# A change to a kernel

A Trainium2 kernel in raw Bass. Each change is traced through the code before it is run; then its result is given, and at the end why.

## The inputs

From the reference program:

~~~python
kernel_name = 'mk_flamingo_gated_d1_seqx_r4_bc7f53'
~~~

The reference program's inputs, by name, type and shape:

~~~text
x: float32 [64, 128, 256]
ctx_1024: float32 [64, 128, 256]
g_xattn: float32 [1]
g_ffn: float32 [1]
L0_xattn_Wq: float32 [256, 256]
L0_xattn_bq: float32 [256]
L0_xattn_Wk: float32 [256, 256]
L0_xattn_bk: float32 [256]
L0_xattn_Wv: float32 [256, 256]
L0_xattn_bv: float32 [256]
L0_xattn_Wo: float32 [256, 256]
L0_xattn_bo: float32 [256]
L0_ffn_w_g: float32 [8, 256]
L0_ffn_c_fc: float32 [8, 256, 1024]
L0_ffn_c_proj: float32 [8, 1024, 256]
~~~

## The kernel

This version passes the check below. Parts that the changes do not touch are left out, as marked.

~~~python
from contextlib import ExitStack
import concourse.bass as bass
from concourse import mybir
F32 = mybir.dt.float32
F32R = mybir.dt.float32r
F16 = mybir.dt.float16
BF16 = mybir.dt.bfloat16
I32 = mybir.dt.int32
ALU = mybir.AluOpType
ACT = mybir.ActivationFunctionType
AX = mybir.AxisListType.X
P = 128
B, S, D = 64, 128, 256
N = B * S
H, HD, W = 16, 16, 16
DC = D // P
GB = 4
GT = GB * S
NGROUP = B // GB
V4 = 4
QB = 32
KW = QB + W
SLOT = 64
# ... lines 24 to 42 left out
C_E8 = C_TOK + TOPK * B
C_PB = C_E8 + E
C_END = C_PB + ST + SPARE
def cnt(k, r, per=1):
    return k * (8 * per) + (r + 1) * per
def gcnt(k, r, per=1):
    return k * (2 * per) + (r // 4 + 1) * per
def build_kernel(nc, x, ctxT, gx, gf, wqT, bq, wkT, bk, wvT, bv, woP, bo, wgT, w1, w2, consts, out):
    ctx = ExitStack()
    with ctx:
        def sb(name, shape, dt=F32):
            return ctx.enter_context(nc.sbuf_tensor(name, shape, dt))
        def sem(name):
            return ctx.enter_context(nc.semaphore(name))
        xn_rows = nc.dram_tensor("xn_rows", [N + TRASH, D], F32, kind="Internal").ap()
        cst = sb("cst", [P, C_END])
        ident = cst[:, C_ID:C_ID + P]
        vmask = cst[:, C_VM:C_VM + V4]
        tok_id = cst[:, C_TOK:C_TOK + TOPK * B]
# ... lines 62 to 64 left out
        gates = sb("gates", [P, 2])
        gtanh = sb("gtanh", [P, 2])
        logits = sb("logits", [P, B, E])
        att = ctx.enter_context(ExitStack())
        def sa(name, shape, dt=F32):
            return att.enter_context(nc.sbuf_tensor(name, shape, dt))
        def pa(name, shape, dt=F32):
            return att.enter_context(nc.psum_tensor(name, shape, dt))
        ps_g = pa("ps_g", [P, 2, 512])
        ps_s = pa("ps_s", [P, 2, 512])
        ps_p = pa("ps_p", [P, 2, 512])
        ps_o = pa("ps_o", [P, 512])
# ... lines 77 to 89 stand in the diff
        c_hl = sa("c_hl", [P, 2, DC, GT], F32R)
        xn = sa("xn", [P, GB, D])
        xT_hl = sa("xT_hl", [P, 2, DC, GT], F32R)
        stat = sa("stat", [P, GB, 6])
        mv = sa("mv", [P, GB, 2])
        rstd = sa("rstd", [P, GB])
        xb = sa("xb", [P, 2, GB, D])
        q_hl = sa("q_hl", [P, 2, DC, GT], F16)
        qd = sa("qd", [P, 2, 2, DC, GT // QB, V4, QB], F16)
        kT = sa("kT", [P, 2, 2, DC, GB, KS], F16)
# ... lines 100 to 109 stand in the diff
        rstd2 = sa("rstd2", [P, 1])
        xn2 = sa("xn2", [P, 2, D])
        x2T = sa("x2T", [P, DC, P])
        var_e = sa("var_e", [P, GB])
        var_e2 = sa("var_e2", [P, 1])
        mhalf = sa("mhalf", [P, GB])
        eps_t = sa("eps_t", [P, GB])
        zrow = sa("zrow", [P, D])
        const_in, weights_in, bias_in = sem("const_in"), sem("weights_in"), sem("bias_in")
        init_dve, init_pool, init_act = sem("init_dve"), sem("init_pool"), sem("init_act")
        x_in = [sem(f"x_in{i}") for i in range(2)]
        c_in = [sem(f"c_in{i}") for i in range(2)]
        dve_ln = sem("dve_ln")
        xn_done, xT_ps, xT_hi, xT_lo = sem("xn_done"), sem("xT_ps"), sem("xT_hi"), sem("xT_lo")
        c_hi, c_lo, xb_done = sem("c_hi"), sem("c_lo"), sem("xb_done")
        q_ps, q_hi, q_lo, qd_done = sem("q_ps"), sem("q_hi"), sem("q_lo"), sem("qd_done")
        k_ps, k_hi, k_lo = sem("k_ps"), sem("k_hi"), sem("k_lo")
# ... lines 127 to 132 stand in the diff
        x2T_ps, x2T_done, lg_ps, lg_done = sem("x2T_ps"), sem("x2T_done"), sem("lg_ps"), sem("lg_done")
        x1_out = [sem(f"x1_out{i}") for i in range(2)]
        xn2_out = [sem(f"xn2_out{i}") for i in range(2)]
        zero_out = sem("zero_out")
        var_done, var2_done = sem("var_done"), sem("var2_done")
        rstd_done, rstd2_done = sem("rstd_done"), sem("rstd2_done")
        x_g = x.rearrange("(g b s) d -> g s b d", b=GB, s=S)
        c_g = ctxT.rearrange("(c p) (g t) -> g p c t", p=P, t=GT)
        def isint(k):
# ... lines 142 to 148 stand in the diff
            with eng.Fori(0, (NGROUP - 2) // 2) as k:
                for r in range(4, 12):
                    step(k, r)
            for r in range(4, 8 + LAGS):
                step((NGROUP - 2) // 2, r)
        def has_next(k, r):
            return not isint(k) or 8 * k + r < B - 4
        block = att.enter_context(nc.Block())
        @block.sync
        def _(sp):
            sp.dma_start(cst[:, :], consts).then_inc(const_in, 16)
            sp.dma_start(gates[:, 0:1], gx.rearrange("(a n) -> a n", a=1).broadcast_to([P, 1])).then_inc(bias_in, 16)
            sp.dma_start(gates[:, 1:2], gf.rearrange("(a n) -> a n", a=1).broadcast_to([P, 1])).then_inc(bias_in, 16)
# ... lines 162 to 168 stand in the diff
            sp.dma_start(cg[:, 0], c_g[0]).then_inc(c_in[0], 16)
            sp.dma_start(wo_sb[:, :, :], woP).then_inc(weights_in, 16)
            sp.dma_start(wg_sb[:, :, :], wgT.rearrange("(c p) e -> p c e", p=P)).then_inc(weights_in, 16)
            sp.dma_start(xg[:, 1], x_g[1]).then_inc(x_in[1], 16)
            sp.dma_start(cg[:, 1], c_g[1]).then_inc(c_in[1], 16)
            sp.wait_ge(init_pool, 1)
            for rows in (xn_rows, out):
                sp.dma_start(rows[N:N + TRASH, :].rearrange("(t p) d -> p t d", p=P),
                             zrow[:, :].unsqueeze(1).to_broadcast([P, STE, D])).then_inc(zero_out, 16)
            def shift_v(k, r):
                g = (r // 4) % 2
                sp.wait_ge(v_hi, gcnt(k, r))
                sp.wait_ge(v_lo, gcnt(k, r))
                sp.dma_start(vw[QB:P, g, 0], vw[0:P - QB, g, 1]).then_inc(v_shift[g], 16)
            sp.wait_ge(init_dve, 3)
            shift_v(0, 0)
            def step(k, r):
                g = (r // 4) % 2
                if r % 4 == 0 and (not isint(k) or 8 * k + r < B - 8):
# ... lines 188 to 194 left out
                if valid(k, r, 2):
                    b = r % 2
                    row = (8 * k + r - 2) * S
                    sp.wait_ge(x1_done, cnt(k, r - 2))
                    sp.dma_start(out[bass.ds(row, S), :], x1[:, b]).then_inc(x1_out[b], 16)
                    sp.wait_ge(xn2_done, cnt(k, r - 2))
# ... lines 201 to 204 left out
            for b in range(2):
                sp.wait_ge(x1_out[b], 16 * (B // 2))
                sp.wait_ge(xn2_out[b], 16 * (B // 2))
            sp.wait_ge(zero_out, 32)
            for g in range(2):
                sp.wait_ge(x_in[g], 16 * 8)
                sp.wait_ge(c_in[g], 16 * 8)
        @block.gpsimd
        def _(pool):
            pool.memset(zrow[:, :], 0.0).then_inc(init_pool, 1)
            pool.memset(mhalf[:, :], -0.5)
# ... lines 216 to 222 stand in the diff
                g = (r // 4) % 2
                pool.wait_ge(c_hi, gcnt(k, r))
                pool.tensor_tensor(c_hl[:, 1], cg[:, g], c_hl[:, 0].bitcast(F32), ALU.subtract).then_inc(c_lo, 1)
            def add_xb(k, r):
                g = (r // 4) % 2
                pool.wait_ge(x_in[g], 16 * (k + r // 8 + 1))
                pool.tensor_tensor(xb[:, g], xg[:, g], gbo[:, :].unsqueeze(1).to_broadcast([P, GB, D]), ALU.add).then_inc(xb_done, 1)
            def rstd_in(k, r):
                pool.wait_ge(dve_ln, gcnt(k, r, 2))
                pool.tensor_tensor(var_e[:, :], mv[:, :, 1], eps_t[:, :], ALU.add).then_inc(var_done, 1)
                pool.wait_ge(var_done, gcnt(k, r))
# ... lines 234 to 238 left out
            def step(k, r):
                if valid(k, r, 2):
                    pool.wait_ge(st2_done, cnt(k, r - 2, 2))
                    pool.tensor_tensor(var_e2[:, :], mv2[:, 1:2], eps_t[:, 0:1], ALU.add).then_inc(var2_done, 1)
                    pool.wait_ge(var2_done, cnt(k, r - 2))
                    pool.tensor_tensor(rstd2[:, :], var_e2[:, :], mhalf[:, 0:1], ALU.pow).then_inc(rstd2_done, 1)
                if has_next(k, r):
                    if r % 4 == 0:
                        split_c(k, r + 4)
                    if r % 4 == 2:
                        if not isint(k) or r >= 4:
                            pool.wait_ge(x1_done, cnt(k, r - 3))
                        add_xb(k, r + 4)
                if r % 4 == 3 and has_next(k, r) and (not isint(k) or 8 * k + r < B - 8):
                    rstd_in(k, r + 5)
            schedule(pool, step)
        @block.scalar
        def _(act):
            act.wait_ge(bias_in, 16 * 6)
# ... lines 258 to 264 stand in the diff
                if not isint(k) or r >= 4:
                    act.wait_ge(v_ps, gcnt(k, r - 4))
                act.activation(c_hl[:, 0], cg[:, g], ACT.Copy).then_inc(c_hi, 1)
            def prep(k, r, part):
                g = (r // 4) % 2
                if part == 0:
                    act.wait_ge(xT_ps, gcnt(k, r))
                    act.activation(xT_hl[:, 0], ps_g[:, :, :], ACT.Copy).then_inc(xT_hi, 1)
                if part == 1:
                    act.wait_ge(q_ps, gcnt(k, r))
                    if not isint(k) or r >= 4:
                        act.wait_ge(qd_done, gcnt(k, r - 4))
                    for c in range(DC):
                        i = act.activation(q_hl[:, 0, c], ps_g[:, c], ACT.Identity, bias=bqk[:, 0, c:c + 1])
                    i.then_inc(q_hi, 1)
                if part == 2:
                    act.wait_ge(k_ps, gcnt(k, r))
                    if k_first(k, r):
                        act.wait_ge(init_dve, 3)
                    for c in range(DC):
# ... lines 285 to 287 left out
                if part == 3:
                    act.wait_ge(v_ps, gcnt(k, r))
                    act.activation(vw[:, g, 1, 0], ps_g[:, :, :].rearrange("p a (b d) -> p (a b) d", d=D), ACT.Copy).then_inc(v_hi, 1)
            def k_first(k, r):
                return isint(k) and k == 0 and r < 8
            ctx_hi(0, 0)
            for part in range(4):
                prep(0, 0, part)
            def step(k, r):
                if r % 4 == 0 and has_next(k, r):
                    ctx_hi(k, r + 4)
                if valid(k, r, 0):
                    act.wait_ge(s_sub, cnt(k, r))
                    win = es[:, r % 2, :, SLOT - KW:SLOT]
                    act.activation(win, win, ACT.Exp, scale=HD ** -0.5).then_inc(e_done, 1)
                if has_next(k, r):
# ... lines 304 to 316 stand in the diff
            def prep(k, r, part):
                g = (r // 4) % 2
                if part == 0:
                    pe.wait_ge(xn_done, gcnt(k, r))
                    if not isint(k) or r >= 4:
                        pe.wait_ge(v_hi, gcnt(k, r - 4))
                        pe.wait_ge(v_lo, gcnt(k, r - 4))
                    for c in range(DC):
                        for b in range(GB):
                            i = pe.transpose(ps_g[:, c, b * P:(b + 1) * P], xn[:, b, c * P:(c + 1) * P], ident)
                    i.then_inc(xT_ps, 1)
                if part in (1, 2):
# ... lines 329 to 336 left out
                        pe.wait_ge(q_lo, gcnt(k, r))
                    for co in range(DC):
                        n = 0
                        for ci in range(DC):
                            for a, b in ((0, 0), (0, 1), (1, 0)):
                                i = pe.matmul(ps_g[:, co], w_hl[:, part - 1, a, ci, co * P:(co + 1) * P], src[:, b, ci],
                                              start=(n == 0), stop=(n == 3 * DC - 1))
                                n += 1
                    i.then_inc(q_ps if part == 1 else k_ps, 1)
                if part == 3:
                    pe.wait_ge(k_hi, gcnt(k, r))
# ... lines 348 to 365 stand in the diff
                g, b = (r // 4) % 2, r % 4
                if b == 0:
                    pe.wait_ge(qd_done, gcnt(k, r))
# ... lines 369 to 375 stand in the diff
                    rows = slice(64 * half, 64 * half + 64)
                    bank = ps_s[:, half].rearrange("p (n s) -> p n s", s=SLOT)
                    pe.matmul(bank[:, :, 0:KW], identb[:, :], bandb[:, :].rearrange("p (n s) -> p n s", s=SLOT)[:, :, 0:KW],
                              start=True, stop=False)
                    for par in range(2):
                        for c in range(DC):
                            for j in range(2):
                                qb = 2 * j + par
                                for a, w in ((0, 0), (0, 1), (1, 0)):
                                    blk = b * 4 + qb
                                    i = pe.matmul(bank[:, par * 4 + c * 2 + j, 0:KW], qd[rows, g, a, c, blk].rearrange("p v s -> p (v s)"),
                                                  kT[rows, g, w, c, b, qb * QB:qb * QB + KW],
                                                  start=False, stop=(par == 1 and c == 1 and j == 1 and a == 1))
                i.then_inc(s_ps, 1)
            def turn_p(k, r):
                pe.wait_ge(e_done, cnt(k, r))
                if not isint(k) or r >= 1:
                    pe.wait_ge(o_done, cnt(k, r - 1))
# ... lines 394 to 402 stand in the diff
            def heads_out(k, r):
# ... lines 404 to 430 stand in the diff
                    i = pe.transpose(ps_m[:, D + c * P:D + (c + 1) * P], xn2[:, r % 2, c * P:(c + 1) * P], ident)
# ... lines 432 to 439 stand in the diff
                    i = pe.matmul(ps_s[:, 0, SLOT - E:SLOT], x2T[:, c], wg_sb[:, c], start=(c == 0), stop=(c == DC - 1))
                i.then_inc(lg_ps, 1)
            def step(k, r):
                if valid(k, r, 0):
                    scores(k, r)
                if valid(k, r, 1):
                    pe.wait_ge(o_done, cnt(k, r - 1))
                    if valid(k, r, 2):
                        pe.wait_ge(oT_done, cnt(k, r - 2))
                if has_next(k, r):
                    prep(k, r + 4, r % 4)
                if valid(k, r, 1):
                    turn_o(k, r - 1)
                if valid(k, r, 2):
                    pe.wait_ge(xn2_done, cnt(k, r - 2))
                    turn_x2(k, r - 2)
                if valid(k, r, 0):
                    turn_p(k, r)
                if valid(k, r, 1):
                    project_o(k, r - 1)
                if valid(k, r, 2):
                    route(k, r - 2)
                if valid(k, r, 0):
                    heads_out(k, r)
# ... lines 464 to 480 stand in the diff
                for b in range(GB):
                    i = dve.bn_stats(stat[:, b], xg[:, g, b])
                i.then_inc(dve_ln, 1)
            def aggregate_in(k, r):
                for b in range(GB):
                    i = dve.bn_aggr(mv[:, b], stat[:, b])
                i.then_inc(dve_ln, 1)
            def norm_out(k, r):
                g = (r // 4) % 2
                dve.wait_ge(rstd_done, gcnt(k, r))
                if not isint(k) or r >= 4:
                    dve.wait_ge(xT_ps, gcnt(k, r - 4))
                for b in range(GB):
                    i = dve.tensor_scalar(xn[:, b], xg[:, g, b], mv[:, b, 0:1], rstd[:, b:b + 1], ALU.subtract, ALU.mult)
                i.then_inc(xn_done, 1)
            def heads_of_q(k, r):
                g = (r // 4) % 2
                dve.wait_ge(q_lo, gcnt(k, r))
                for v in range(V4):
                    i = dve.tensor_scalar(qd[:, g, :, :, :, v].rearrange("p a c n s -> p (a c n) s"), q_hl[:, :, :, :].rearrange("p a c (n s) -> p (a c n) s", s=QB),
                                          vmask[:, v:v + 1], None, ALU.mult)
                i.then_inc(qd_done, 1)
            def prep(k, r, part):
                g = (r // 4) % 2
                if part == 0:
                    dve.wait_ge(xT_hi, gcnt(k, r))
                    dve.tensor_tensor(xT_hl[:, 1], ps_g[:, :, :], xT_hl[:, 0].bitcast(F32), ALU.subtract).then_inc(xT_lo, 1)
                if part == 1:
                    dve.wait_ge(q_hi, gcnt(k, r))
                    for c in range(DC):
                        i = dve.scalar_tensor_tensor(out=q_hl[:, 1, c], in0=ps_g[:, c], scalar=bqk[:, 0, c:c + 1], in1=q_hl[:, 0, c],
                                                     op0=ALU.add, op1=ALU.subtract)
                    i.then_inc(q_lo, 1)
                if part == 2:
                    dve.wait_ge(k_hi, gcnt(k, r))
                    for c in range(DC):
                        i = dve.scalar_tensor_tensor(out=kT[:, g, 1, c, :, KPAD:KS], in0=ps_g[:, c].rearrange("p (b s) -> p b s", b=GB),
                                                     scalar=bqk[:, 1, c:c + 1], in1=kT[:, g, 0, c, :, KPAD:KS],
                                                     op0=ALU.add, op1=ALU.subtract)
                    i.then_inc(k_lo, 1)
                if part == 3:
                    dve.wait_ge(v_hi, gcnt(k, r))
# ... lines 523 to 528 stand in the diff
            for part in range(4):
                prep(0, 0, part)
                if part == 1:
                    heads_of_q(0, 0)
            norm_in(0, 4)
            dve.wait_ge(dve_ln, 3)
            aggregate_in(0, 4)
            def soft(k, r):
                sc = ps_s[:, :, :].rearrange("p a (n s) -> p (a n) s", s=SLOT)[:, :, 0:KW]
                dve.wait_ge(s_ps, cnt(k, r))
# ... lines 539 to 566 stand in the diff
                dve.wait_ge(y_ps, cnt(k, r))
                dve.wait_ge(xb_done, gcnt(k, r))
                if not isint(k) or r >= 2:
# ... lines 570 to 575 stand in the diff
                dve.bn_aggr(mv2[:, :], stat2[:, :]).then_inc(st2_done, 1)
            def norm2(k, r):
                b = r % 2
                dve.wait_ge(rstd2_done, cnt(k, r))
                if not isint(k) or r >= 2:
                    dve.wait_ge(xn2_out[b], 16 * (4 * k + r // 2))
                    dve.wait_ge(x2T_ps, cnt(k, r - 2))
                dve.tensor_scalar(xn2[:, b], x1[:, b], mv2[:, 0:1], rstd2[:, 0:1], ALU.subtract, ALU.mult).then_inc(xn2_done, 1)
            def keep_logits(k, r):
                dve.wait_ge(lg_ps, cnt(k, r))
                dve.tensor_copy(logits[:, bass.ds(8 * k + r, 1)].rearrange("p a e -> p (a e)"), ps_s[:, 0, SLOT - E:SLOT]).then_inc(lg_done, 1)
            def step(k, r):
# ... lines 588 to 597 stand in the diff
                if r % 4 == 0 and has_next(k, r):
                    norm_out(k, r + 4)
                if valid(k, r, 0):
# ... lines 601 to 610 stand in the diff
                    dve.wait_ge(dve_ln, gcnt(k, r + 5, 2) - 1)
                if valid(k, r, 0):
                    low_p(k, r)
                if ahead:
# ... lines 615 to 620 stand in the diff
        route_and_experts(nc, ctx, cst, gtanh, logits, xn_rows, w1, w2, out)
def route_and_experts(nc, ctx, cst, gtanh, logits, xn_rows, w1, w2, out):
    def sb(name, shape, dt=F32):
        return ctx.enter_context(nc.sbuf_tensor(name, shape, dt))
    def sem(name):
        return ctx.enter_context(nc.semaphore(name))
    ident = cst[:, C_ID:C_ID + P]
    KT = TOPK * B
    idx_all = sb("idx_all", [P, ST + SPARE], I32)
    p_all = sb("p_all", [P, ST + SPARE])
    w_raw = sb("we_raw", [P, 2, DC * F])
    w_hl = sb("we_hl", [P, 2, 2, 2, DC * F], F32R)
    NPIECE = 8
    PIECE = 2 * DC * F // NPIECE
    raw_in, w_hi, w_lo = sem("raw_in"), sem("w_hi"), sem("w_lo")
    w1_e = w1.rearrange("e (c p) f -> e p c f", p=P)
    w2_e = w2.rearrange("e (c p) d -> e p c d", p=P)
    def load_weights(sp, e):
        sp.dma_start(w_raw[:, 0].rearrange("p (c f) -> p c f", c=DC), w1_e[e]).then_inc(raw_in, 16)
# ... lines 640 to 642 left out
    def split_hi(act, buf, n):
        return act.activation(piece(w_hl[:, buf, 0], n), piece(w_raw[:, :], n), ACT.Copy)
    def split_lo(eng, buf, n):
        return eng.tensor_tensor(piece(w_hl[:, buf, 1], n), piece(w_raw[:, :], n), piece(w_hl[:, buf, 0], n).bitcast(F32), ALU.subtract)
    with ExitStack() as rt:
        def sr(name, shape, dt=F32):
            return rt.enter_context(nc.sbuf_tensor(name, shape, dt))
        oh = sr("oh", [P, TOPK, B, E])
        lg2 = sr("lg2", [P, B, E])
        tmp = sr("tmp", [P, B, E])
        top = sr("top", [P, TOPK, B])
        eid = sr("eid", [P, TOPK, B])
        io8 = sr("io8", [P, E])
        dlt, ex, den, inv = sr("dlt", [P, B]), sr("ex", [P, B]), sr("den", [P, B]), sr("inv", [P, B])
        prob = sr("prob", [P, TOPK, B])
# ... lines 658 to 671 left out
        seq, exp_done, sums_ps = sem("seq"), sem("exp_done"), sem("sums_ps")
        hot_done, hot_used, table_ps = sem("hot_done"), sem("hot_used"), sem("table_ps")
        dlt_done = sem("dlt_done")
        def bc(ap):
            return ap.unsqueeze(2).to_broadcast([P, B, E])
# ... lines 677 to 693 left out
        def _(dve):
# ... lines 695 to 699 left out
            iota = cst[:, C_E8:C_E8 + E].unsqueeze(1).to_broadcast([P, B, E])
            then(dve.tensor_scalar(io8[:, :], cst[:, C_E8:C_E8 + E], float(E), None, ALU.add))
            src = logits[:, :, :]
            for k in range(TOPK):
                then(dve.tensor_reduce(top[:, k], src, AX, ALU.max))
                then(dve.tensor_tensor(tmp[:, :, :], src, bc(top[:, k]), ALU.is_equal))
                then(dve.scalar_tensor_tensor(out=tmp[:, :, :], in0=tmp[:, :, :], scalar=-float(E),
                                              in1=io8[:, :].unsqueeze(1).to_broadcast([P, B, E]), op0=ALU.mult, op1=ALU.add))
                then(dve.tensor_reduce(eid[:, k], tmp[:, :, :], AX, ALU.min))
                then(dve.tensor_tensor(oh[:, k], iota, bc(eid[:, k]), ALU.is_equal))
                if k == 0:
                    then(dve.scalar_tensor_tensor(out=lg2[:, :, :], in0=oh[:, 0], scalar=-3.0e38, in1=src, op0=ALU.mult, op1=ALU.add))
                    src = lg2[:, :, :]
            dve.tensor_tensor(dlt[:, :], top[:, 1], top[:, 0], ALU.subtract).then_inc(dlt_done, 1)
            dve.wait_ge(exp_done, 1)
            then(dve.tensor_scalar(den[:, :], ex[:, :], 1.0, None, ALU.add))
            then(dve.reciprocal(inv[:, :], den[:, :]))
            then(dve.tensor_scalar(prob[:, 0], inv[:, :], gtanh[:, 1:2], None, ALU.mult))
            then(dve.tensor_tensor(prob[:, 1], prob[:, 0], ex[:, :], ALU.mult))
# ... lines 719 to 722 left out
            while d < KT:
                b = sc[n % 2]
                dve.tensor_copy(b[:, 0:d], a[:, 0:d])
                then(dve.tensor_tensor(b[:, d:KT], a[:, d:KT], a[:, 0:KT - d], ALU.add))
                a, d, n = b, 2 * d, n + 1
            b = sc[n % 2]
            then(dve.tensor_tensor(b[:, :, :], a[:, :, :], tot[:, :, :], ALU.subtract))
            flat = b[:, :, :].rearrange("p t e -> p (t e)")
            then(dve.tensor_tensor(flat, ps_pre[:, :, :].rearrange("p a b -> p (a b)"), flat, ALU.add))
            then(dve.tensor_tensor(b[:, :, :], b[:, :, :], oh[:, :, :, :].rearrange("p k t e -> p (k t) e"), ALU.mult))
            then(dve.tensor_reduce(rank[:, :], b[:, :, :], AX, ALU.add))
            then(dve.tensor_scalar(valid_t[:, :], rank[:, :], float(CAP), None, ALU.is_lt))
            then(dve.scalar_tensor_tensor(out=slot_f[:, :], in0=eid[:, :, :].rearrange("p k t -> p (k t)"), scalar=float(CAP), in1=rank[:, :],
                                          op0=ALU.mult, op1=ALU.add))
# ... lines 737 to 741 left out
            then(dve.scalar_tensor_tensor(out=hi_f[:, :], in0=hi_f[:, :], scalar=1.0, in1=valid_t[:, :], op0=ALU.add, op1=ALU.mult))
            dve.tensor_scalar(hi_f[:, :], hi_f[:, :], -1.0, None, ALU.add)
            dve.tensor_tensor(tokv[:, :], cst[:, C_TOK:C_TOK + KT], rank[:, :], ALU.subtract)
            then(dve.tensor_tensor(pval[:, :], prob[:, :, :].rearrange("p k t -> p (k t)"), valid_t[:, :], ALU.mult))
            def hot(t, j):
                dve.tensor_scalar(at_row[:, j], cst[:, C_I128:C_I128 + P], lo_f[:, bass.ds(t, 1)], None, ALU.is_equal)
                dve.tensor_scalar(at_col[:, j, 0:ST], cst[:, C_I160:C_I160 + ST], hi_f[:, bass.ds(t, 1)], tokv[:, bass.ds(t, 1)],
                                  ALU.is_equal, ALU.mult)
                dve.tensor_scalar(at_col[:, j, ST:2 * ST], cst[:, C_I160:C_I160 + ST], hi_f[:, bass.ds(t, 1)], pval[:, bass.ds(t, 1)],
                                  ALU.is_equal, ALU.mult).then_inc(hot_done, 1)
# ... lines 752 to 760 left out
            dve.tensor_tensor(idx_all[:, 0:ST], ps_tab[:, 0:ST], cst[:, C_PB:C_PB + ST], ALU.add)
            dve.tensor_copy(idx_all[:, ST:ST + SPARE], cst[:, C_PB + ST:C_PB + ST + SPARE])
        @block.tensor
        def _(pe):
            pe.wait_ge(dlt_done, 1)
            for k in range(TOPK):
                rows = oh[:, k].rearrange("p t e -> p (t e)")
                pe.matmul(ps_pre[:, k], cst[:, C_TRI:C_TRI + P], rows, start=True, stop=True)
                i = pe.matmul(ps_tot[:, k], cst[:, C_ONE:C_ONE + P], rows, start=True, stop=True)
# ... lines 770 to 784 left out
    rows_in = sb("rows_in", [P, 2, SUB, D])
    xT = sb("xe_T", [P, 2, 2, DC, MT], F32R)
# ... lines 787 to 790 left out
    y_sb = sb("y_sb", [P, 2, SUB, D])
    ps_x = ctx.enter_context(nc.psum_tensor("pe_x", [P, DC, 512], F32))
# ... lines 793 to 795 left out
    staged, gate_done = sem("staged"), sem("gate_done")
    g_in = [sem(f"g_in{i}") for i in range(2)]
    xe_ps, xe_hi, xe_lo = sem("xe_ps"), sem("xe_hi"), sem("xe_lo")
    h_ps, relu_done, sq_done, h_hi, h_lo, g2_done = sem("h_ps"), sem("relu_done"), sem("sq_done"), sem("h_hi"), sem("h_lo"), sem("g2_done")
    ye_ps, ye_sb, y_out = sem("ye_ps"), sem("ye_sb"), sem("y_out")
# ... lines 801 to 816 left out
    def _(pool):
        def gate(k, r, n):
            pool.wait_ge(gate_done, k * GATES + (5 * r + n + 1))
            pool.tensor_tensor(gate_t[:, 0:1], ident[:, 0:1], ident[:, 0:1], ALU.add).then_inc(gate_done, 1)
# ... lines 821 to 829 left out
        def scatter(k, r):
            for s in range(SUB):
# ... lines 832 to 835 left out
                pool.indirect_dma_start(out, bass.IndirectOffsetOnAxis(ap=idx_st[:, r % RM, s:s + 1], axis=0),
                                        y_sb[:, r % 2, s], None, compute_op=ALU.add).then_inc(y_out, 16)
        pool.tensor_tensor(gate_t[:, 0:1], ident[:, 0:1], ident[:, 0:1], ALU.add).then_inc(gate_done, 1)
# ... lines 839 to 855 left out
    def _(act):
        def x_hi(k, r):
            act.wait_ge(xe_ps, X0 + mc(k, r))
            act.activation(xT[:, r % 2, 0], ps_x[:, :, :], ACT.Copy).then_inc(xe_hi, 1)
        def evac(k, r):
            for s in range(SUB):
# ... lines 862 to 865 left out
                act.activation(y_sb[:, r % 2, s], ps_y[:, s, 0:D], ACT.Copy, scale=p_st[:, r, s:s + 1]).then_inc(ye_sb, 1)
        act.activation(gate_t[:, 2:3], ident[:, 0:1], ACT.Copy).then_inc(ye_sb, X0)
# ... lines 868 to 895 left out
    def _(pe):
        def turn(k, r):
# ... lines 898 to 901 left out
            for c in range(DC):
# ... lines 903 to 905 left out
        def first_layer(k, r, f):
# ... lines 907 to 916 left out
            for c in range(DC):
                for w, a in ((0, 0), (0, 1), (1, 0)):
                    i = pe.matmul(ps_h[:, f % 2], w_hl[:, e, w, 0, c * F + f * P:c * F + (f + 1) * P], xT[:, r % 2, a, c],
                                  start=(n == 0), stop=(n == 3 * DC - 1))
                    n += 1
            i.then_inc(h_ps, 1)
        def second_layer(k, r, f):
# ... lines 924 to 926 left out
            for s in range(SUB):
# ... lines 928 to 931 left out
                for a, w in ((0, 0), (0, 1), (1, 0)):
                    i = pe.matmul(ps_y[:, s, 0:D], h_hl[:, f % HR, a, s * P:(s + 1) * P], w_hl[:, e, w, 1, f * D:(f + 1) * D],
# ... lines 934 to 939 left out
        turn(0, 0)
        with pe.Fori(0, E // 2) as k:
            for r in range(RM):
                for f in range(FC):
                    first_layer(k, r, f)
                    if f == 4:
                        turn(k, r + 1)
# ... lines 947 to 952 left out
    def _(dve):
# ... lines 954 to 956 left out
        def x_lo(k, r):
            dve.wait_ge(xe_hi, mc(k, r))
            dve.tensor_tensor(xT[:, r % 2, 1], ps_x[:, :, :], xT[:, r % 2, 0].bitcast(F32), ALU.subtract).then_inc(xe_lo, 1)
# ... lines 960 to 962 left out
        with dve.Fori(0, E // 2) as k:
            for r in range(RM):
                for f in range(FC):
                    n = r * FC + f
                    dve.wait_ge(relu_done, nch(k, r, f))
                    dve.tensor_tensor(sq_sb[:, f % 2], r_sb[:, f % 2], r_sb[:, f % 2], ALU.mult).then_inc(sq_done, 1)
                    dve.wait_ge(sq_done, nch(k, r, f))
                    dve.wait_ge(h_hi, nch(k, r, f))
                    dve.tensor_tensor(h_hl[:, f % HR, 1], sq_sb[:, f % 2], h_hl[:, f % HR, 0].bitcast(F32), ALU.subtract).then_inc(h_lo, 1)
# ... lines 972 to 975 left out
def pack_constants():
# ... lines 977 to 980 left out
    q = p % QB
    for half_block in range(8):
        par, j = half_block // 4, half_block % 2
        qb = 2 * j + par
        k = np.arange(KW)
# ... lines 986 to 988 left out
        c[:, C_BAND + half_block * SLOT:C_BAND + half_block * SLOT + KW] = np.where(ok, 0.0, NEG)
    c[:, C_VM:C_VM + V4] = ((p[:, None] % 64) // 16) == np.arange(V4)[None]
# ... lines 991 to 994 left out
    c[:, C_TOK:C_TOK + TOPK * B] = (np.arange(TOPK * B)[None] % B) * S + p[:, None] - N
# ... lines 996 to 998 left out
def kernel(x, ctx_1024, g_xattn, g_ffn, L0_xattn_Wq, L0_xattn_bq, L0_xattn_Wk, L0_xattn_bk, L0_xattn_Wv, L0_xattn_bv,
           L0_xattn_Wo, L0_xattn_bo, L0_ffn_w_g, L0_ffn_c_fc, L0_ffn_c_proj):
# ... lines 1001 to 1003 left out
    def lay(a, *steps):
        a = np.asarray(a)
        for kind, how in steps:
            a = a.reshape(how) if kind == "reshape" else a.transpose(how)
        return np.ascontiguousarray(a)
    arrays = {
        "x": lay(x, ("reshape", (N, D))),
        "ctxT": lay(ctx_1024, ("reshape", (N, D)), ("turn", (1, 0))),
        "gx": lay(g_xattn),
        "gf": lay(g_ffn),
        "wqT": lay(L0_xattn_Wq, ("turn", (1, 0))),
        "bq": lay(L0_xattn_bq, ("reshape", (DC, P)), ("turn", (1, 0))),
# ... lines 1016 to 1023 stand in the diff
        "w2": lay(L0_ffn_c_proj),
        "consts": pack_constants(),
    }
    nc = bacc.Bacc("TRN2", target_bir_lowering=False, num_devices=1)
    args = [nc.dram_tensor(f"in_{n}", a.shape, mybir.dt.from_np(a.dtype), kind="ExternalInput").ap() for n, a in arrays.items()]
    args.append(nc.dram_tensor("out_rows", (N + TRASH, D), F32, kind="ExternalOutput").ap())
    build_kernel(nc, *args)
    r = run_bass_kernel_spmd(nc, [{f"in_{n}": a for n, a in arrays.items()}], core_ids=[0])
    return r.results[0]["out_rows"][:N].reshape(B, S, D)
~~~

## The check

Each version is built for the chip and then run in the instruction-level simulator with its race detector on. The run must end, and the outputs must be finite and agree with the reference within bounds. A version can fail by a data race, a semaphore race, a deadlock, NaN or inf, wrong values, a read of memory that it has not written, or a refusal by the build. The simulator fills memory that was never written with NaN and refuses most reads of bytes that still belong to an earlier tile.

## Change 1, to the kernel above

~~~diff
--- before.py
+++ after.py
@@ -77,13 +77,11 @@
         ps_m = pa("ps_m", [P, 512])
         w_raw = sa("w_raw", [P, 3, DC, D])
         w_hl = sa("w_hl", [P, 3, 2, DC, D], F32R)
-        wo_sb = sa("wo_sb", [64, V4, D])
+        wo_sb = sa("wo_sb", [P, 2, D])
         wg_sb = sa("wg_sb", [P, DC, E])
         bqk = sa("bqk", [P, 2, DC])
-        bv_raw = sa("bv_raw", [1, D])
-        bv_hl = sa("bv_hl", [1, 2, D], F32R)
-        one_h = sa("one_h", [P, 1], F16)
-        one_r = sa("one_r", [1, P], F32R)
+        bv_raw = sa("bv_raw", [P, 2])
+        bv_rows = sa("bv_rows", [P, 2, P])
         gbo = sa("gbo", [P, D])
         xg = sa("xg", [P, 2, GB, D])
         cg = sa("cg", [P, 2, DC, GT])
@@ -100,10 +98,11 @@
         vw = sa("vw", [P, 2, 2, 2, GB, D], F16)
         mx = sa("mx", [P, 16])
         es = sa("es", [P, 2, 16, SLOT])
-        rinv = sa("rinv", [P, 2, 8])
+        esum = sa("esum", [P, 16])
+        rinv = sa("rinv", [P, 2, 2, 4])
         pT = sa("pT", [P, 2, 8, P], F16)
         osb = sa("osb", [P, 16, HD])
-        oT = sa("oT", [64, V4, 4, QB])
+        oT = sa("oT", [P, 2, 4, QB])
         x1 = sa("x1", [P, 2, D])
         stat2 = sa("stat2", [P, 6])
         mv2 = sa("mv2", [P, 2])
@@ -127,6 +126,7 @@
         v_ps, v_hi, v_lo = sem("v_ps"), sem("v_hi"), sem("v_lo")
         v_shift = [sem(f"v_shift{i}") for i in range(2)]
         s_ps, mx_done, s_sub, e_done = sem("s_ps"), sem("mx_done"), sem("s_sub"), sem("e_done")
+        sum_done, bv_ps = sem("sum_done"), sem("bv_ps")
         pT_ps, pT_hi, pT_lo, rinv_done = sem("pT_ps"), sem("pT_hi"), sem("pT_lo"), sem("rinv_done")
         o_ps, o_done, oT_ps, oT_done = sem("o_ps"), sem("o_done"), sem("oT_ps"), sem("oT_done")
         y_ps, x1_done, st2_done, xn2_done = sem("y_ps"), sem("x1_done"), sem("st2_done"), sem("xn2_done")
@@ -142,7 +142,7 @@
             return isinstance(k, int)
         def valid(k, r, lag):
             return not isint(k) or (8 * k + r - lag >= 0 and 8 * k + r - lag < B)
-        LAGS = 3
+        LAGS = 2
         def schedule(eng, step):
             for r in range(4):
                 step(0, r)
@@ -162,7 +162,7 @@
             sp.dma_start(gbo[:, :], bo.rearrange("(a n) -> a n", a=1).broadcast_to([P, D])).then_inc(bias_in, 16)
             sp.dma_start(bqk[:, 0, :], bq).then_inc(bias_in, 16)
             sp.dma_start(bqk[:, 1, :], bk).then_inc(bias_in, 16)
-            sp.dma_start(bv_raw[:, :], bv.rearrange("(a n) -> a n", a=1)).then_inc(bias_in, 16)
+            sp.dma_start(bv_raw[:, :], bv).then_inc(bias_in, 16)
             sp.dma_start(xg[:, 0], x_g[0]).then_inc(x_in[0], 16)
             for n, w in enumerate((wqT, wkT, wvT)):
                 sp.dma_start(w_raw[:, n], w.rearrange("(c p) n -> p c n", p=P)).then_inc(weights_in, 16)
@@ -216,7 +216,7 @@
             pool.memset(eps_t[:, :], EPS)
             pool.memset(es[:, :, :, :], 0.0).then_inc(init_pool, 1)
             pool.wait_ge(init_act, 1)
-            pool.wait_ge(bias_in, 16 * 6)
+            pool.wait_ge(init_dve, 4)
             pool.tensor_scalar(gbo[:, :], gbo[:, :], gtanh[:, 0:1], None, ALU.mult).then_inc(init_pool, 1)
             pool.wait_ge(init_pool, 3)
             def split_c(k, r):
@@ -258,7 +258,6 @@
             act.activation(gtanh[:, :], gates[:, :], ACT.Tanh).then_inc(init_act, 1)
             act.wait_ge(weights_in, 16 * 5)
             act.activation(w_hl[:, :, 0], w_raw[:, :], ACT.Copy).then_inc(init_act, 1)
-            act.activation(bv_hl[:, 0], bv_raw[:, :], ACT.Copy).then_inc(init_act, 1)
             def ctx_hi(k, r):
                 g = (r // 4) % 2
                 act.wait_ge(c_in[g], 16 * (k + r // 8 + 1))
@@ -304,13 +303,17 @@
                     prep(k, r + 4, r % 4)
                 if valid(k, r, 1):
                     act.wait_ge(oT_ps, cnt(k, r - 1))
-                    act.activation(oT[:, :, :, :], ps_o[0:64, :].rearrange("p (q v s) -> p v q s", q=4, v=V4), ACT.Copy).then_inc(oT_done, 1)
+                    for half in range(2):
+                        i = act.activation(oT[64 * half:64 * half + 64], ps_o[0:64, :].rearrange("p (q v s) -> p v q s", q=4, v=V4)[:, 2 * half:2 * half + 2],
+                                           ACT.Copy)
+                    i.then_inc(oT_done, 1)
                 if valid(k, r, 2):
                     act.wait_ge(x2T_ps, cnt(k, r - 2))
                     act.activation(x2T[:, :, :], ps_m[:, D:2 * D].rearrange("p (c n) -> p c n", c=DC), ACT.Copy).then_inc(x2T_done, 1)
                 if valid(k, r, 0):
-                    act.wait_ge(pT_ps, cnt(k, r))
-                    act.activation(pT[:, 0], ps_p[:, :, :].rearrange("p a (b n) -> p (a b) n", n=P), ACT.Copy).then_inc(pT_hi, 1)
+                    for h in range(2):
+                        act.wait_ge(pT_ps, cnt(k, r, 2) - 1 + h)
+                        act.activation(pT[:, 0, 4 * h:4 * h + 4], ps_p[:, h].rearrange("p (b n) -> p b n", n=P), ACT.Copy).then_inc(pT_hi, 1)
             schedule(act, step)
         @block.tensor
         def _(pe):
@@ -348,18 +351,19 @@
                     pe.wait_ge(k_lo, gcnt(k, r))
                     for b in range(GB):
                         dst = ps_g[:, b // 2, (b % 2) * D:(b % 2 + 1) * D]
-                        for hl in range(2):
-                            pe.matmul(dst, one_r[:, :], bv_hl[:, hl], start=(hl == 0), stop=False)
                         n = 0
                         for ci in range(DC):
                             for a, w in ((0, 0), (0, 1), (1, 0)):
                                 i = pe.matmul(dst, c_hl[:, a, ci, b * P:(b + 1) * P], w_hl[:, 2, w, ci],
-                                              start=False, stop=(n == 3 * DC - 1))
+                                              start=(n == 0), stop=(n == 3 * DC - 1))
                                 n += 1
                     i.then_inc(v_ps, 1)
             pe.wait_ge(const_in, 16)
-            pe.wait_ge(init_act, 3)
+            pe.wait_ge(init_act, 2)
             pe.wait_ge(init_dve, 3)
+            for i in range(2):
+                m = pe.matmul(ps_m[:, 0:D], bv_rows[:, i], wo_sb[:, i], start=(i == 0), stop=(i == 1))
+            m.then_inc(bv_ps, 1)
             for part in range(4):
                 prep(0, 0, part)
             def scores(k, r):
@@ -369,7 +373,7 @@
                     pe.wait_ge(k_hi, gcnt(k, r))
                     pe.wait_ge(k_lo, gcnt(k, r))
                 if not isint(k) or r >= 1:
-                    pe.wait_ge(rinv_done, cnt(k, r - 1))
+                    pe.wait_ge(s_sub, cnt(k, r - 1))
                 if not isint(k) or r >= 3:
                     pe.wait_ge(lg_done, cnt(k, r - 3))
                 for half in range(2):
@@ -394,9 +398,10 @@
                 for n in range(8):
                     i = pe.transpose(ps_p[:, n // 4, (n % 4) * P:(n % 4 + 1) * P],
                                      es[:, r % 2, 2 * n:2 * n + 2].rearrange("p a s -> p (a s)"), ident)
-                i.then_inc(pT_ps, 1)
+                    if n % 4 == 3:
+                        i.then_inc(pT_ps, 1)
             def turn_o(k, r):
-                o = osb[:, :, :].rearrange("p (j a h c) d -> p j a (h c d)", j=2, h=2, a=2)
+                o = osb[:, :, :].rearrange("p (j a c h) d -> p j a (c h d)", j=2, h=2, a=2)
                 for qb in range(4):
                     i = pe.transpose(ps_o[0:64, qb * P:(qb + 1) * P], o[:, qb // 2, qb % 2], ident)
                 i.then_inc(oT_ps, 1)
@@ -404,27 +409,26 @@
                 g, b = (r // 4) % 2, r % 4
                 if b == 0:
                     pe.wait_ge(v_shift[g], 16 * (k + r // 8 + 1))
-                pe.wait_ge(pT_hi, cnt(k, r))
-                pe.wait_ge(pT_lo, cnt(k, r))
-                for j in range(2):
-                    rows = slice(64 * j, 64 * j + 64)
-                    for n in range(8):
-                        half, par, c = n // 4, (n // 2) % 2, n % 2
-                        d0 = c * P + half * 64
-                        m = par * 4 + half * 2 + c
-                        for a, w in ((0, 0), (0, 1), (1, 0)):
-                            pe.matmul(ps_p[:, j, m * 64:(m + 1) * 64], pT[rows, a, n], vw[rows, g, par, w, b, d0:d0 + 64],
-                                      start=(a == 0 and w == 0), stop=(a == 1))
-                        for a in range(2):
-                            i = pe.matmul(ps_s[:, j, m * SLOT + KW:m * SLOT + KW + 1], pT[rows, a, n], one_h[rows, :],
-                                          start=(a == 0), stop=(a == 1))
+                for half in range(2):
+                    pe.wait_ge(pT_hi, cnt(k, r, 2) - 1 + half)
+                    pe.wait_ge(pT_lo, cnt(k, r, 2) - 1 + half)
+                    for j in range(2):
+                        rows = slice(64 * j, 64 * j + 64)
+                        for par in range(2):
+                            for c in range(DC):
+                                n = half * 4 + par * 2 + c
+                                d0 = c * P + half * 64
+                                m = j * 4 + par * 2 + c
+                                for a, w in ((0, 0), (0, 1), (1, 0)):
+                                    i = pe.matmul(ps_p[:, half, m * 64:(m + 1) * 64], pT[rows, a, n], vw[rows, g, par, w, b, d0:d0 + 64],
+                                                  start=(a == 0 and w == 0), stop=(a == 1))
                 i.then_inc(o_ps, 1)
             def project_o(k, r):
                 pe.wait_ge(oT_done, cnt(k, r))
                 if not isint(k) or r >= 1:
                     pe.wait_ge(x2T_done, cnt(k, r - 1))
-                for v in range(V4):
-                    i = pe.matmul(ps_m[:, 0:D], oT[:, v].rearrange("p q s -> p (q s)"), wo_sb[:, v], start=(v == 0), stop=(v == V4 - 1))
+                for v in range(2):
+                    i = pe.matmul(ps_m[:, 0:D], oT[:, v].rearrange("p q s -> p (q s)"), wo_sb[:, v], start=(v == 0), stop=(v == 1))
                 i.then_inc(y_ps, 1)
             def turn_x2(k, r):
                 for c in range(DC):
@@ -432,8 +436,6 @@
                 i.then_inc(x2T_ps, 1)
             def route(k, r):
                 pe.wait_ge(x2T_done, cnt(k, r))
-                if isint(k) and 8 * k + r == B - 2:
-                    pe.wait_ge(rinv_done, B)
                 if not isint(k) or r >= 1:
                     pe.wait_ge(lg_done, cnt(k, r - 1))
                 for c in range(DC):
@@ -464,17 +466,16 @@
             schedule(pe, step)
         @block.vector
         def _(dve):
-            dve.memset(one_r[:, :].bitcast(F32), 1.0)
-            dve.memset(one_h[:, :], 1.0)
             for g in range(2):
                 dve.memset(kT[:, g, :, :, :, 0:KPAD].rearrange("p a c b s -> p (a c b) s"), 0.0)
                 dve.memset(vw[0:QB, g, 0].rearrange("p a b d -> p (a b d)"), 0.0)
             dve.wait_ge(const_in, 16)
             dve.tensor_copy(identb[:, :], ident)
             dve.tensor_copy(bandb[:, :], cst[:, C_BAND:C_BAND + 512]).then_inc(init_dve, 1)
-            dve.wait_ge(init_act, 3)
+            dve.wait_ge(init_act, 2)
             dve.tensor_tensor(w_hl[:, :, 1], w_raw[:, :], w_hl[:, :, 0].bitcast(F32), ALU.subtract).then_inc(init_dve, 1)
-            dve.tensor_tensor(bv_hl[:, 1], bv_raw[:, :], bv_hl[:, 0].bitcast(F32), ALU.subtract).then_inc(init_dve, 1)
+            dve.wait_ge(bias_in, 16 * 6)
+            dve.tensor_copy(bv_rows[:, :, :], bv_raw[:, :].unsqueeze(2).to_broadcast([P, 2, P])).then_inc(init_dve, 1)
             def norm_in(k, r):
                 g = (r // 4) % 2
                 dve.wait_ge(x_in[g], 16 * (k + r // 8 + 1))
@@ -523,6 +524,8 @@
                     dve.tensor_tensor(vw[:, g, 1, 1], ps_g[:, :, :].rearrange("p a (b d) -> p (a b) d", d=D), vw[:, g, 1, 0],
                                       ALU.subtract).then_inc(v_lo, 1)
             norm_in(0, 0)
+            dve.wait_ge(bv_ps, 1)
+            dve.tensor_tensor(gbo[:, :], ps_m[:, 0:D], gbo[:, :], ALU.add).then_inc(init_dve, 1)
             dve.wait_ge(dve_ln, 1)
             aggregate_in(0, 0)
             norm_out(0, 0)
@@ -539,28 +542,34 @@
                 dve.tensor_reduce(mx[:, :], sc, AX, ALU.max).then_inc(mx_done, 1)
                 dve.wait_ge(mx_done, cnt(k, r))
                 if r >= 2 or not isint(k):
-                    dve.wait_ge(pT_ps, cnt(k, r - 2))
+                    dve.wait_ge(pT_ps, cnt(k, r - 2, 2))
                 else:
                     dve.wait_ge(init_pool, 3)
                 dve.tensor_tensor(es[:, r % 2, :, SLOT - KW:SLOT], sc, mx[:, :].unsqueeze(2).to_broadcast([P, 16, KW]),
                                   ALU.subtract).then_inc(s_sub, 1)
             def low_p(k, r):
-                dve.wait_ge(pT_hi, cnt(k, r))
-                dve.tensor_tensor(pT[:, 1], ps_p[:, :, :].rearrange("p a (b n) -> p (a b) n", n=P), pT[:, 0], ALU.subtract).then_inc(pT_lo, 1)
+                for h in range(2):
+                    dve.wait_ge(pT_hi, cnt(k, r, 2) - 1 + h)
+                    dve.tensor_tensor(pT[:, 1, 4 * h:4 * h + 4], ps_p[:, h].rearrange("p (b n) -> p b n", n=P), pT[:, 0, 4 * h:4 * h + 4],
+                                      ALU.subtract).then_inc(pT_lo, 1)
+            def sum_weights(k, r):
+                dve.wait_ge(e_done, cnt(k, r))
+                dve.tensor_reduce(esum[:, :], es[:, r % 2, :, SLOT - KW:SLOT], AX, ALU.add).then_inc(sum_done, 1)
             def invert_sums(k, r):
+                dve.wait_ge(sum_done, cnt(k, r))
+                if not isint(k) or r >= 1:
+                    dve.wait_ge(o_done, cnt(k, r - 1))
+                dve.reciprocal(rinv[:, :, :, :].rearrange("p h j x -> p h x j"), esum[:, :].rearrange("p (h x j) -> p h x j", h=2, j=2)).then_inc(rinv_done, 1)
+            def take_o(k, r):
+                dve.wait_ge(rinv_done, cnt(k, r))
                 dve.wait_ge(o_ps, cnt(k, r))
                 if not isint(k) or r >= 1:
-                    dve.wait_ge(o_done, cnt(k, r - 1))
-                dve.reciprocal(rinv[:, :, :], ps_s[:, :, :].rearrange("p j (n s) -> p j n s", s=SLOT)[:, :, :, KW]).then_inc(rinv_done, 1)
-            def take_o(k, r):
-                dve.wait_ge(rinv_done, cnt(k, r))
-                if not isint(k) or r >= 1:
                     dve.wait_ge(oT_ps, cnt(k, r - 1))
-                o = ps_p[:, :, :].rearrange("p a (n d) -> p (a n) d", d=64)
+                o = ps_p[:, :, :].rearrange("p a (n d) -> p a n d", d=64)
                 for v in range(V4):
                     rows = slice(32 * v, 32 * v + 32)
-                    i = dve.tensor_tensor(osb[rows], o[rows, :, v * HD:(v + 1) * HD],
-                                          rinv[rows].rearrange("p j n -> p (j n)").unsqueeze(2).to_broadcast([32, 16, HD]), ALU.mult)
+                    i = dve.tensor_tensor(osb[rows].rearrange("p (n h) d -> p h n d", h=2), o[rows, :, :, v * HD:(v + 1) * HD],
+                                          rinv[rows].rearrange("p h j x -> p h (j x)").unsqueeze(3).to_broadcast([32, 2, 8, HD]), ALU.mult)
                 i.then_inc(o_done, 1)
             def residual(k, r):
                 b, g = r % 2, (r // 4) % 2
@@ -570,6 +579,8 @@
                     dve.wait_ge(x1_out[b], 16 * (4 * k + r // 2))
                 dve.scalar_tensor_tensor(out=x1[:, b], in0=ps_m[:, 0:D], scalar=gtanh[:, 0:1], in1=xb[:, g, r % 4],
                                          op0=ALU.mult, op1=ALU.add).then_inc(x1_done, 1)
+            def stats2(k, r):
+                b = r % 2
                 dve.wait_ge(x1_done, cnt(k, r))
                 dve.bn_stats(stat2[:, :], x1[:, b]).then_inc(st2_done, 1)
             def aggregate2(k, r):
@@ -588,10 +599,6 @@
                 if valid(k, r, 2):
                     dve.wait_ge(st2_done, cnt(k, r - 2, 2) - 1)
                 if valid(k, r, 1):
-                    invert_sums(k, r - 1)
-                if valid(k, r, 3):
-                    keep_logits(k, r - 3)
-                if valid(k, r, 1):
                     take_o(k, r - 1)
                 if valid(k, r, 2):
                     aggregate2(k, r - 2)
@@ -601,10 +608,14 @@
                     soft(k, r)
                 if valid(k, r, 2):
                     norm2(k, r - 2)
+                if valid(k, r, 0):
+                    sum_weights(k, r)
                 if has_next(k, r):
                     if r % 4 == 2:
                         heads_of_q(k, r + 4)
                     prep(k, r + 4, r % 4)
+                if valid(k, r, 0):
+                    invert_sums(k, r)
                 ahead = r % 4 == 3 and has_next(k, r) and (not isint(k) or 8 * k + r < B - 8)
                 if ahead:
                     norm_in(k, r + 5)
@@ -615,6 +626,10 @@
                     aggregate_in(k, r + 5)
                 if valid(k, r, 1):
                     residual(k, r - 1)
+                if valid(k, r, 2):
+                    keep_logits(k, r - 2)
+                if valid(k, r, 1):
+                    stats2(k, r - 1)
             schedule(dve, step)
             dve.wait_ge(lg_done, B)
         att.close()
@@ -1016,8 +1031,8 @@
         "wkT": lay(L0_xattn_Wk, ("turn", (1, 0))),
         "bk": lay(L0_xattn_bk, ("reshape", (DC, P)), ("turn", (1, 0))),
         "wvT": lay(L0_xattn_Wv, ("turn", (1, 0))),
-        "bv": lay(L0_xattn_bv),
-        "woP": lay(L0_xattn_Wo, ("turn", (1, 0)), ("reshape", (DC, 2, V4, HD, D)), ("turn", (1, 0, 3, 2, 4)), ("reshape", (64, V4, D))),
+        "bv": lay(L0_xattn_bv, ("reshape", (DC, 2, 2, 2, HD)), ("turn", (2, 0, 1, 4, 3)), ("reshape", (P, 2))),
+        "woP": lay(L0_xattn_Wo, ("turn", (1, 0)), ("reshape", (DC, 2, 2, 2, HD, D)), ("turn", (2, 0, 1, 4, 3, 5)), ("reshape", (P, 2, D))),
         "bo": lay(L0_xattn_bo),
         "wgT": lay(L0_ffn_w_g, ("turn", (1, 0))),
         "w1": lay(L0_ffn_c_fc),
~~~

### Trace

1. The hunks, in order.
 - Buffers: `wo_sb` becomes [P,2,D], `bv_raw` [P,2], `bv_rows` is new, and `one_h`, `one_r`, `bv_hl` go. `esum` is new, `rinv` is [P,2,2,4], `oT` is [P,2,4,QB].
 - Semaphores `sum_done`, `bv_ps` are new. `LAGS` goes 3 to 2.
 - Pool waits `init_dve` 4 before scaling `gbo`.
 - ACT drops `bv_hl`, copies `oT` in two partition halves, and copies `pT` by `ps_p` bank.
 - PE drops the V bias, adds a bias matmul into `ps_m`, and `scores` waits on `s_sub`. `turn_p` increments twice, `turn_o` reorders, `heads_out` writes `ps_p[:, half]`, `project_o` uses two matmuls, and `route` loses a wait.
 - DVE changes its init, `soft`, `low_p`, `sum_weights`, `invert_sums`, `take_o`, `stats2` and the step order.
 - Host layouts of `bv` and `woP` change.

2. Init counts. `init_act` has `gtanh` (1) and `w_hl` (2), so the waits for 2 are met. `init_dve` has bandb 1, weights 2, `bv_rows` 3, `gbo` 4. PE waits 3 before reading `bv_rows`. `wo_sb` landed, since `init_act` 2 follows `weights_in` 16*5, which covers five weight DMAs. DVE waits for all six bias DMAs before `bv_raw` and `gbo`. PE's `bv_ps` needs nothing of `init_dve` 4, and DVE waits on it after `norm_in(0, 0)`. Pool then goes on to its rstd work. No cycle appears.

3. Does the bias fold correctly? The matmul gives sum over p,i of bv[p,i]*wo[p,i,:], in every row. `gbo` becomes that plus bo, then times tanh(gx). `residual` adds it through `xb`, and softmax weights sum to one. The algebra holds for query rows whose window holds no zero padding, rows 15 on in each sequence.

4. Head order. `take_o` writes osb slot n*2+h with n = j*4+par*2+c, so slot = j*8+par*4+c*2+h. `turn_o` reads `(j a c h)`, and qb = 2j+par picks j and a. The transpose gives partition (c h d), free (v s). ACT puts v = 2a+i at partitions 64a onward, index i. `woP` has reshape (c,h,a,i,hd,D) and turn (2,0,1,4,3,5), which gives (a,c,h,hd,i,D). `bv` takes the same order. They agree. The 64-partition copy starts at 0 or 64.

5. Sums. `esum` index is half*8+par*4+c*2+j, read as `(h x j)` with x = par*2+c, and stored as h,j,x. `take_o` multiplies bank h, slot (j x), which matches m = j*4+par*2+c. `sum_weights` waits `e_done`, and `invert_sums` waits `sum_done` and o_done(r-1). `esum` reuse: take_o(r-1) waited rinv_done(r-1) before sum_weights(r). The operands have three free dims at most.

6. `pT_ps`, `pT_hi`, `pT_lo` now count two per step. At r=0 the waits are 1 and 2; at r=5, 11 and 12; at k=7, r=7, 127 and 128. `soft` waits the full cnt(k, r-2, 2). Bank 0 of `ps_p` is read by ACT while PE fills bank 1, then by DVE while ACT reads bank 1. PE writes bank 0 only after pT_lo's first half. The engines stay on separate banks.

7. `ps_s`. Could scores(r) overwrite a read? s_sub(r-1) follows DVE's reads of the scores. `route(k, r - 2)` in step r runs after turn_p(r), hence after e_done(r) and s_sub(r). keep_logits(r-2) reads at the end of step r, and scores(r+1) waits lg_done for exactly r-2. At the tail, r=8 and r=9 take logits 62 and 63, so `LAGS` 2 gives B. The dropped `rinv_done` wait guarded PSUM sums that no longer exist.

8. Progress of the new DVE order. keep_logits(r-2) waits on route(r-2) in PE step r, which needs norm2(r-2), turn_p(r) and project_o(r-1), all supplied by earlier DVE work of step r. stats2(r-1) follows, and its first reader, aggregate2, is in step r+1. st2_done still gains two per row.

9. `ps_m`. project_o(r-1) overwrites what residual(r-2) read, and xn2_done(r-2), waited in the same PE step, covers that. project_o(0) overwrites the bias product, but it comes after oT_done(0), reached through DVE's take_o(0), which follows the `gbo` addition in DVE's FIFO.

10. `heads_out` row tiles. Old lines: `rows = slice(64 * j, 64 * j + 64)` with output `ps_p[:, j, m * 64:(m + 1) * 64]`, so each 64-row tile had its own bank. New output: `ps_p[:, half, m * 64:(m + 1) * 64]` with `m = j * 4 + par * 2 + c`. For half=0, j=0 the stationary is pT rows 0-63 and writes bank 0 columns 0-255. For j=1 it is rows 64-127 and writes bank 0 columns 256-511, all 128 partitions both times. Is anything between them? The last matmul of j=0 (m=3, a=1) is followed at once by j=1, m=4, a=0. The waits `pT_hi`, `pT_lo` stand only at the head of `half`, and `i.then_inc(o_ps, 1)` only after both halves. Half=1 repeats this in bank 1.

11. Does PE order suffice? The Trainium skill's PSUM page says two TensorE writes from different row tiles of one tiling mode into one bank and quadrant collide, with error 1004 from 4 fp32 columns upward, and that software must synchronise them. Its TensorE page says matmuls in distinct row groups run concurrently, starting about 4 ns apart. Both are K=64 tiles, 64 columns each, sharing all four quadrants. The columns are disjoint, but the rule goes by bank. `scores` keeps 64-row tile `half` in bank `half`, so its parallel tiles do not meet.

12. Weighing. The counts, layouts, sums and bank hand-offs between engines close. The one open place in the ordering is the j=0 to j=1 boundary in `heads_out`, met at row 0 and in every row after. Whether the race detector models row tiles is not shown, so doubt remains. If it does, the forecast is a PSUM bank conflict in the first `heads_out`.

Verdict before the run: it fails with a data race (chance of passing: 42 in 100).

### Result

The version failed with a data race.

~~~text
PsumBankConflict: PSUM bank conflict (core 0): PE WRITE(ps_p) and the earlier PE WRITE(ps_p) both use PSUM bank 4, partitions 0-31, and nothing orders them: the earlier instruction is PE instruction #136 and engine PE is only synchronized with PE instructions through #120. PSUM collision: two Tensor Engine matmuls from different row tiles (stationary operands at SBUF partitions 0 and 64, tiling mode 64x128) write the same PSUM bank quadrant (partitions 0-127 and 0-127) without ordering. The PE array runs different row tiles of one tiling mode concurrently; on trn2 this is NRT error 1004 (PSUM_COLLISION) at 4 or more fp32 columns per matmul and silently wrong sums at 1-2 columns.
Prior Instruction I-921 :  PE Matmult out=[dt.float32@ps_p_set+192:[[1024, 128], [1, 64]]] in=[dt.float16@vw_set+2176:[[8192, 64], [1, 64]], dt.float16@pT_set+1408:[[2048, 64], [1, 128]]] start_tensor_calc=False stop_tensor_calc=True tile_size=(64, 128) tile_position=(0, 0) 
Current Instruction I-922 :  PE Matmult out=[dt.float32@ps_p_set+256:[[1024, 128], [1, 64]]] in=[dt.float16@vw_set+524288:[[8192, 64], [1, 64]], dt.float16@pT_set+131072:[[2048, 64], [1, 128]]] start_tensor_calc=True stop_tensor_calc=False tile_size=(64, 128) tile_position=(64, 0) 
~~~

## Trying a fix

Step 10 found it, by the rule in step 11: I-921 ends `j` 0's columns 192 to 255 and I-922 starts `j` 1's at 256, both in `ps_p` bank 4, from row tiles 0 and 64. Both halves need a wait at that boundary.

~~~diff
--- before.py
+++ after.py
@@ -127,5 +127,5 @@
         v_shift = [sem(f"v_shift{i}") for i in range(2)]
         s_ps, mx_done, s_sub, e_done = sem("s_ps"), sem("mx_done"), sem("s_sub"), sem("e_done")
-        sum_done, bv_ps = sem("sum_done"), sem("bv_ps")
+        sum_done, bv_ps, o_tile = sem("sum_done"), sem("bv_ps"), sem("o_tile")
         pT_ps, pT_hi, pT_lo, rinv_done = sem("pT_ps"), sem("pT_hi"), sem("pT_lo"), sem("rinv_done")
         o_ps, o_done, oT_ps, oT_done = sem("o_ps"), sem("o_done"), sem("oT_ps"), sem("oT_done")
@@ -415,4 +415,6 @@
                     for j in range(2):
                         rows = slice(64 * j, 64 * j + 64)
+                        if j == 1:
+                            pe.wait_ge(o_tile, cnt(k, r, 2) - 1 + half)
                         for par in range(2):
                             for c in range(DC):
@@ -423,4 +425,6 @@
                                     i = pe.matmul(ps_p[:, half, m * 64:(m + 1) * 64], pT[rows, a, n], vw[rows, g, par, w, b, d0:d0 + 64],
                                                   start=(a == 0 and w == 0), stop=(a == 1))
+                        if j == 0:
+                            i.then_inc(o_tile, 1)
                 i.then_inc(o_ps, 1)
             def project_o(k, r):
~~~

Each `j` 0 tile's last matmul raises `o_tile`, and `j` 1 waits for it before touching that bank. At row 0 the waits are 1 and 2, at row 63 127 and 128, always after their own increment in PE order. The bank-by-half overlap stays. Half 1's first tile uses the other bank. One semaphore more and a fault hidden behind the early stop are the remaining risks. Chance of passing: 85 in 100.

The patched version passed the check.

The run confirms that ordering the two row tiles in each half closes the conflict and that the self-wait on `o_tile` neither deadlocks nor races; the patched version was not run on a chip. The patch cures the fault and keeps the bank-by-half hand-off. It gives up only the overlap of the `j` 0 and `j` 1 tiles within one half. The waits of the two halves were not tested apart.

## Why change 1 failed

The rule is in the Trainium skill's PSUM page: matmuls from different row tiles of one tiling mode must not write one bank and quadrant unsynchronised, and queue order does not suffice. Before the change `heads_out` had the same row tiles but wrote `ps_p[:, j, ...]`, one bank per tile. A chip would be harmed: the page measured error 1004 at 4 or more fp32 columns, and these matmuls have 64.

The trace in hindsight. The forecast before the first run was right, and steps 10 and 11 decided it: the one found the unordered boundary, the other applied the rule by bank and quadrant. The result settles the doubt of step 12: the race detector does model row tiles. The patched version keeps the init, bias, head-order, sums and `ps_s` changes, and the `rinv` layout and `take_o` indexing as well, and the check passes with all of them.

To carry over. When a change re-indexes the outputs of matmuls whose stationary operands start at different partitions, such as 0 and 64, check that no two row tiles of one tiling mode write the same PSUM bank and quadrant without a wait or an explicit drain between them; disjoint columns and queue order are not enough.
